# A change to a kernel

A Trainium2 kernel in raw Bass. Each change is traced through the code before it is run; then its result is given, and at the end why.

## The inputs

From the reference program:

~~~python
kernel_name = 'mk_early_fusion_d2_tok_img256_r4_7f3a3f'
~~~

The reference program's inputs, by name, type and shape:

~~~text
x: float32 [128, 1, 84, 84]
txt: float32 [128, 32, 64]
L0_tok_W: float32 [7, 64]
L0_tok_b: float32 [64]
L0_attn_c: float32 [1, 64, 64]
L0_ffn_router_w: float32 [8, 64]
L0_ffn_w1: float32 [8, 64, 64]
L0_ffn_b1: float32 [8, 64]
L0_ffn_w2: float32 [8, 64, 64]
L0_ffn_b2: float32 [8, 64]
L1_attn_Wq: float32 [64, 512]
L1_attn_Wk: float32 [64, 512]
L1_attn_Wv: float32 [64, 512]
L1_attn_Wo: float32 [512, 64]
L1_ffn_W1: float32 [64, 256]
L1_ffn_b1: float32 [256]
L1_ffn_Wg: float32 [256, 8]
L1_ffn_bg: float32 [8]
L1_ffn_Wd: float32 [8, 256, 64]
L1_ffn_bd: float32 [8, 64]
~~~

## The kernel

This version passes the check below. Parts that the changes do not touch are left out, as marked.

~~~python
import numpy as np
from contextlib import ExitStack
import concourse.bass as bass
from concourse import mybir
F32 = mybir.dt.float32
F32R = mybir.dt.float32r
ALU = mybir.AluOpType
ACT = mybir.ActivationFunctionType
AX_X = mybir.AxisListType.X
B = 128
IMG = 84
G8 = 8
T = 96
TI = G8 * G8
D = 64
NMAP = 7
NE = 8
HEADS = 8
GB = 4
GT = GB * T
NG = B // GB
CH = NE * D // 128
RING = 4
# ... lines 24 to 26 left out
HC = HID // 128
NT = GT // 128
WIDE = NE * D + NE
# ... lines 30 to 32 left out
BIAS_HIGH, BIAS_LOW = 64, 96
# ... lines 34 to 42 left out
class Norm:
    def __init__(self, sb, sem, tag, nb):
        def two(name, cols):
            return [sb(f"{tag}_{name}{i}", [T, cols], F32) for i in range(2)]
# ... lines 47 to 102 left out
def tokens(nc, sb, pb, sem, A, P):
    CB = 16
    NC = B // CB
    R = 4 * G8
    MAPS = NMAP * G8
    TILES = 4
    PT = CB // TILES
    QC = 4
    CD = D // 4
    with ExitStack() as tmp:
        def scratch(name, shape, dt=F32):
            return tmp.enter_context(nc.sbuf_tensor(name, shape, dt))
        x = [scratch(f"image{i}", [IMG, CB * IMG]) for i in range(4)]
        rows = scratch("row_filters", [IMG, R])
        cols = scratch("col_filters", [IMG, 4 * MAPS])
# ... lines 118 to 120 left out
        spread = [scratch(f"maps_spread{i}", [MAPS + 1, CB * TI]) for i in range(2)]
# ... lines 122 to 129 left out
        ps = [pb(f"tok_ps{i}", [128, 512]) for i in range(8)]
# ... lines 131 to 162 left out
        tile_parts = lambda t: [slice(0, CB)] if t < NC - 1 else [slice(0, CB // 2), slice(CB // 2, CB)]
# ... lines 164 to 167 left out
        for s in range(2):
            at = slice(s * D, (s + 1) * D)
            weights += [(P["wq_raw"][at, :], A["L1_attn_Wq"]), (P["wk_raw"][at, :], A["L1_attn_Wk"]),
                        (P["wv_raw"][at, :], A["L1_attn_Wv"]),
                        (P["router"][at, s * NE:(s + 1) * NE], A["L0_ffn_router_w"].rearrange("e d -> d e")),
                        (P["up_raw"][at, :].rearrange("p (e f) -> p e f", e=NE), w1)]
        weights += [(P["wo_raw"][:, :], A["L1_attn_Wo"].rearrange("(u h) c -> u (h c)", h=HEADS)),
                    (P["rank"][:, :], A["c_rank"]), (P["sel_raw"][:, :], A["c_sel"]),
                    (P["stack_raw"][:, :], A["c_stack"]), (P["centre"][:, :], A["c_centre"]),
                    (P["down"][:, :].rearrange("p (k c) -> p k c", k=CH),
                     A["L0_ffn_w2"].rearrange("(k two) f c -> (two f) k c", two=2)),
                    (P["up_bias"][:, :], A["L0_ffn_b1"].rearrange("(k two) f -> (two f) k", two=2))]
        weights += [(P["bias_raw"][at + i * NE:at + (i + 1) * NE, D:2 * D], A["L0_ffn_b2"]) for at in (0, GATE_COPY) for i in range(2)]
        assert len(weights) == WEIGHT_LOADS
        with nc.Block() as block:
            @block.sync
            def _(sp):
                def load(k):
# ... lines 186 to 189 left out
                    if k == 0:
                        sp.dma_start(cols[:, :], A["c_cols"]).then_inc(filters, 16)
                    sp.dma_start(halves(P["h"][TI:T, k * CB * D:(k + 1) * CB * D], CB),
                                 A["txt"][k * CB:(k + 1) * CB].rearrange("b t d -> t b d")).then_inc(text[k], 16)
                def load_toeplitz(k):
                    at = slice(k * CD * T, (k + 1) * CD * T)
                    sp.dma_start(toeplitz[:, at], A["c_toeplitz"][:, at]).then_inc(toeplitz_loaded, 16)
# ... lines 197 to 206 left out
            def _(pool):
# ... lines 208 to 210 left out
                for t in spread:
# ... lines 212 to 217 left out
                for t in range(NC):
# ... lines 219 to 224 left out
                    for at in tile_parts(t):
                        nc.gpsimd.tensor_tensor(rstd[t % 3][:, at], variance[t % 2][:, at], P["norm_consts"][0][:, at],
                                                ALU.pow).then_inc(rstd_ready, 1)
            @block.tensor
            def _(pe):
# ... lines 230 to 246 left out
                def filter_columns(k):
# ... lines 248 to 250 left out
                    for r in range(4):
                        last = nc.tensor.matmul(ps_maps[k % 2][0:MAPS, 0:128], cols[:, r * MAPS:(r + 1) * MAPS],
                                                z[k % 2][:, r * 128:(r + 1) * 128], start=(r == 0), stop=(r == 3))
                    last.then_inc(mapped, 1)
                def project(k):
# ... lines 256 to 260 left out
                    for b in range(CB):
                        s, n = b % 2, b // 2
                        last = nc.tensor.matmul(ps_tok[k % 2][s * TI:(s + 1) * TI, n * D:(n + 1) * D],
                                                spread[k % 2][:, b * TI:(b + 1) * TI], proj[:, :],
# ... lines 265 to 319 left out
            def _(act):
# ... lines 321 to 332 left out
                def spread_maps(k):
# ... lines 334 to 336 left out
                    to = spread[k % 2][0:MAPS, :].rearrange("p (n j) -> p n j", j=G8)
# ... lines 338 to 379 left out
                nc.scalar.activation(P["value"][:, :], values[:, 0:CH * D], ACT.Copy).then_inc(fold_read, 1)
            @block.vector
            def _(dve):
# ... lines 383 to 399 left out
                def scale_tile(t):
                    for n, at in enumerate(tile_parts(t)):
                        dve.wait_ge(rstd_ready, t + 1 + n)
                        nc.vector.scalar_tensor_tensor(out=some(ub, t)[:, at], in0=halves(deviation[t % 3][:, :], CB)[:, at],
                                                       scalar=float(D) ** 0.5, in1=over(rstd[t % 3][:, at], D),
# ... lines 405 to 412 left out
                for n in range(D // QC):
                    dve.wait_ge(convolved, n + 1)
                    at = hb[:, :, n * QC:(n + 1) * QC]
                    nc.vector.tensor_tensor(at, at, ps[n % 8][0:T, :].rearrange("p (c b) -> p b c", c=QC),
# ... lines 417 to 452 left out
def choice_top(nc, dve, C, P, k, logits):
    at = logits.rearrange("p (b e) -> p b e", e=NE)
    choice_step(dve, C, k, 1, nc.vector.tensor_reduce(C.top[:, :], at, axis=AX_X, op=ALU.max))
    choice_step(dve, C, k, 2, nc.vector.tensor_tensor(by_expert(C.below), at, over(C.top[:, :], NE), ALU.subtract))
    choice_first(nc, dve, C, P, k, 3, C.first)
def choice_next(nc, dve, C, P, k):
    choice_step(dve, C, k, 6, nc.vector.scalar_tensor_tensor(out=C.below[:, :], in0=C.first[:, :], scalar=NEVER,
                                                             in1=C.below[:, :], op0=ALU.mult, op1=ALU.add))
# ... lines 461 to 481 left out
def choice_turn(nc, pe, C, P, k, to):
    pe.wait_ge(C.step_done, (k + 1) * STEPS)
    for i in range(2):
        last = nc.tensor.transpose(to[:, i * T:(i + 1) * T], C.gates[k % 2][:, i * 128:(i + 1) * 128],
                                   P["ident"][0:T, 0:T])
    last.then_inc(C.turned, 1)
# ... lines 488 to 490 left out
def choice_low(nc, dve, C, k, ps):
    dve.wait_ge(C.copied, k + 1)
    nc.vector.tensor_tensor(C.low[k % 2][:, :], ps, C.high[k % 2][:, :].bitcast(F32), ALU.subtract).then_inc(C.rested, 1)
def choice_store(queue, C, P, k, quarter, part, which):
    n = QB // GB // 2
    for i in range(2):
        at = quarter * 2 * n + i * n
        queue.dma_start(P["gates"][which, at:at + n].rearrange("g e b t -> (g e b) t"),
                        part[k % 2][:, i * T:(i + 1) * T].bitcast(F32)).then_inc(P["gates_stored"][quarter], 16)
def route(nc, sb, pb, sem, A, P):
    RB = 8
# ... lines 502 to 504 left out
    PER = NRG // NQ
    WARM_UP = 8
    with ExitStack() as tmp:
        def scratch(name, shape, dt=F32):
            return tmp.enter_context(nc.sbuf_tensor(name, shape, dt))
        C = P["choice"]
# ... lines 511 to 515 left out
        high, low = ([scratch(f"ln2_{n}{i}", [128, PAIRS * T], F32R) for i in range(RING)] for n in ("high", "low"))
        router = scratch("router_centred", [128, 2 * NE])
        minus = scratch("minus_ident", [128, 128], F32R)
        ps_turn = [pb(f"route_turn{i}", [128, 512]) for i in range(2)]
        ps_logit = [pb(f"route_logit{i}", [128, 512]) for i in range(NQ)]
        ps_gates = [pb(f"route_gates{i}", [128, 512]) for i in range(2)]
# ... lines 522 to 528 left out
        stored = [sem(f"ln2_stored{i}") for i in range(RING)]
# ... lines 530 to 537 left out
        with nc.Block() as block:
            @block.vector
            def _(dve):
# ... lines 541 to 561 left out
                for t in range(NRG + 1):
                    if t < NRG:
                        moments(t)
                    if t >= 10 and t % PER == 2:
                        k = t // PER - 2
                        choice_low(nc, dve, C, k, ps_gates[k % 2][:, 0:2 * T])
# ... lines 568 to 575 left out
                    if t == 1:
                        dve.wait_ge(weights_copied, 2)
                        nc.vector.tensor_tensor(P["up_low"][:, :], ps_gates[0][:, :], P["up_high"][:, :].bitcast(F32),
# ... lines 579 to 581 left out
                choice_low(nc, dve, C, NQ - 2, ps_gates[NQ % 2][:, 0:2 * T])
            @block.scalar
            def _(act):
# ... lines 585 to 589 left out
                def copy_turned(t):
                    q, r = t % 2, t % RING
                    act.wait_ge(turned, t + 1)
                    if t >= RING:
                        act.wait_ge(stored[r], 64 * (t // RING))
# ... lines 595 to 598 left out
                def copy_rest(t):
                    q, r = t % 2, t % RING
# ... lines 601 to 606 left out
                nc.scalar.activation(P["up_high"][:, :], ps_gates[0][:, :], ACT.Copy).then_inc(weights_copied, 1)
# ... lines 608 to 626 left out
            def _(pool):
                nc.gpsimd.memset(C.half[:, :], 0.5).then_inc(C.half_set, 1)
                for t in range(NRG):
# ... lines 630 to 640 left out
                    if t == 2:
                        pool.wait_ge(loaded, 16 * WEIGHT_LOADS)
                        nc.gpsimd.memset(P["sel"][:, :].bitcast(F32), 0.0).then_inc(sel_cleared, 1)
                        nc.gpsimd.tensor_copy(P["stack_ident"][:, :], P["stack_raw"][:, :])
                    if t == 4:
                        pool.wait_ge(sel_cleared, 1)
                        nc.gpsimd.tensor_copy(P["sel"][0:2 * NE, :], P["sel_raw"][:, :]).then_inc(sel_cleared, 1)
# ... lines 648 to 659 left out
            def _(sp):
                def store_part(t, part, i):
                    to = P["xs"][i * D:(i + 1) * D, t * RB * T:(t + 1) * RB * T].rearrange(
                        "p (m s t) -> p m s t", s=2, t=T)
                    for s in range(2):
                        sp.dma_start(to[:, :, s, :].bitcast(F32),
                                     part[t % RING][s * D:(s + 1) * D, :].bitcast(F32).rearrange("p (m t) -> p m t", t=T)
                                     ).then_inc(stored[t % RING], 16)
# ... lines 668 to 682 left out
                for s in stored:
                    sp.wait_ge(s, 64 * (NRG // RING))
            @block.tensor
            def _(pe):
# ... lines 687 to 696 left out
                def deduct(t):
                    pe.wait_ge(copied, t + 1)
                    pe.wait_ge(full_copied, t + 1)
                    nc.tensor.matmul(ps_turn[t % 2][:, 0:PAIRS * T], minus[:, :], high[t % RING][:, :], start=False,
                                     stop=True, skip_group_check=True).then_inc(deducted, 1)
                def score(t):
                    pe.wait_ge(full_copied, t + 1)
                    at = ps_logit[t // PER][0:T, (t % PER) * RB * NE:(t % PER + 1) * RB * NE].rearrange(
                        "p (m n) -> p m n", m=PAIRS)
                    for m in range(PAIRS):
                        last = nc.tensor.matmul(at[:, m], full[t % 2][:, m * T:(m + 1) * T], router[:, :],
# ... lines 708 to 713 left out
                for t in range(NRG + 1):
                    if t < NRG:
                        turn(t)
                    if t == 1:
                        pe.wait_ge(weights_copied, 3)
                    if t >= 1:
                        deduct(t - 1)
                        score(t - 1)
                    if t == 8:
                        pe.wait_ge(up_split, 1)
                    if t >= 8 and t % PER == 0:
                        k = t // PER - 2
                        if k >= 2:
                            pe.wait_ge(C.rested, k - 1)
                        choice_turn(nc, pe, C, P, k, ps_gates[k % 2])
                for _ in range(WARM_UP):
                    nc.tensor.matmul(ps_logit[0][:, :], P["up_high"][:, 0:128], P["up_high"][:, :], start=True, stop=True)
def run_bodies(eng, body, first, last, steady_first, steady_last):
    assert (steady_last - steady_first + 1) % 2 == 0
    for g in range(first, steady_first):
        body(g, g % 2, g)
    with eng.Fori(0, (steady_last - steady_first + 1) // 2) as i:
        for k in range(2):
            body(i * 2 + (steady_first + k), (steady_first + k) % 2, None)
    for g in range(steady_last + 1, last + 1):
        body(g, g % 2, g)
class Half:
    def __init__(self, twice):
        self.twice = twice
    def __mul__(self, k):
        assert k % 2 == 0
        return self.twice * (k // 2)
def nth_of_parity(g, q):
    return Half(g + (2 - q))
def within(edge, shift, low=0):
    return edge is None or low <= edge - shift < NG
def at_least(edge, shift, low):
    return edge is None or edge - shift >= low
def run_rings(eng, body, first, last, steady_first, steady_last):
    assert (steady_last - steady_first + 1) % RING == 0
    for g in range(first, steady_first):
        body(g, g % RING, g)
    with eng.Fori(0, (steady_last - steady_first + 1) // RING) as i:
        for k in range(RING):
            body(i * RING + (steady_first + k), (steady_first + k) % RING, None)
    for g in range(steady_last + 1, last + 1):
        body(g, g % RING, g)
def experts(nc, sb, pb, sem, A, P):
    GH = GT // 2
    with ExitStack() as tmp:
        def scratch(name, shape, dt=F32):
            return tmp.enter_context(nc.sbuf_tensor(name, shape, dt))
        L = Norm(scratch, sem, "ln3", GB)
# ... lines 767 to 782 stand in the diff
        gated_ready = sem("ex_gated")
        downed = sem("ex_downed")
        copied = sem("ex_copied")
        turned_back = sem("ex_turned_back")
        updated = sem("ex_updated")
        turned = sem("ex_turned")
        evacuated = sem("ex_turned_copied")
        xn_stored = [sem(f"ex_xn_stored{i}") for i in range(2)]
        xt_stored = [sem(f"ex_xt_stored{i}") for i in range(2)]
        hb = halves(P["h"][:, :], B)
        h_at = lambda g: hb[:, bass.ds(g * GB, GB), :]
# ... lines 794 to 800 stand in the diff
        RUN = (-2, NG + 3, 6, NG - 3)
        WARM_UP = 6
        AHEAD = (NG - 2, NG - 1)
        with nc.Block() as block:
            @block.sync
            def _(sp):
# ... lines 807 to 817 stand in the diff
                        sp.wait_ge(gate_cleared, RING)
                        sp.wait_ge(P["gates_stored"][0], 64)
                    if within(edge, -2):
                        load(g + 2, (r + 2) % RING, edge)
                    if edge == 3:
                        sp.wait_ge(C.copied, LAST + 1)
                        choice_store(sp, C, P, LAST, LAST, C.high, 0)
                        sp.wait_ge(C.rested, LAST + 1)
                        choice_store(sp, C, P, LAST, LAST, C.low, 1)
                    if within(edge, 4):
                        sp.wait_ge(L.normed, g - 3)
                        sp.dma_start(P["xn_dram"][:, bass.ds((g - 4) * GB * D, GB * D)], xn[q][:, :]
                                     ).then_inc(xn_stored[q], 16)
                        sp.wait_ge(evacuated, g - 3)
                        to = P["xt_dram"][:, bass.ds((g - 4) * GT, GT)].rearrange("f (m s t) -> f m s t", s=2, t=T)
                        for s in range(2):
                            sp.dma_start(to[:, :, s, :], xt[q][side(s), :].rearrange("f (m t) -> f m t", t=T)
                                         ).then_inc(xt_stored[q], 16)
                    if edge in AHEAD:
                        t = edge - AHEAD[0]
                        sp.wait_ge(xt_stored[t], 32)
                        load_x(sp, P, t, t)
                    if edge == 5:
                        for k in range(1, LAST + 1):
                            sp.wait_ge(P["gates_stored"][k], 64)
                        with nc.allow_non_contiguous_dma(reason="a few small transposed weights"):
                            for dst, raw in late_loads(A, P):
                                sp.dma_start(dst, raw).then_inc(P["late_loaded"], 16)
                run_rings(sp, body, *RUN)
                for i in range(2):
                    sp.wait_ge(xn_stored[i], 16 * (NG // 2))
# ... lines 849 to 868 stand in the diff
                        pe.wait_ge(copied, g)
                    x = P["xs"][:, bass.ds(g * GT, GT)]
                    nc.tensor.matmul(ps_down[:, 0:GH], P["stack_ident"][:, :], of_half(x, 1), start=True, stop=False,
                                     skip_group_check=True)
                    nc.tensor.matmul(ps_down[:, 0:GH], P["down_bias"][:, :], of_half(gate[r][:, :], 1), start=False,
                                     stop=False, skip_group_check=True)
                    nc.tensor.matmul(ps_down[0:D, 0:GH], P["stack_ident"][:, D:2 * D], of_half(x, 0), start=False,
                                     stop=False, skip_group_check=True)
                    nc.tensor.matmul(ps_down[0:D, 0:GH], P["down_bias"][:, D:2 * D], of_half(gate[r][:, :], 0),
                                     start=False, stop=False, skip_group_check=True)
                def down(g, r, edge):
                    for c in range(CH):
                        pe.wait_ge(gated_ready, g * CH + (c + 1))
                        for s in range(2):
                            last = nc.tensor.matmul(ps_down[side(s), 0:GH], P["down"][:, c * D:(c + 1) * D],
                                                    of_half(cols(gated[r % 2], c), s), start=False, stop=(c == CH - 1),
                                                    skip_group_check=True)
                    last.then_inc(downed, 1)
                def turn_back(g, q, edge):
                    pe.wait_ge(copied, g + 1)
                    if edge == 3:
                        pe.wait_ge(C.rested, LAST + 1)
                    if at_least(edge, 5, 0):
                        pe.wait_ge(evacuated, g - 2)
                    elif at_least(edge, 3, 0):
                        pe.wait_ge(updated, g)
                    for m in range(GB // 2):
                        last = nc.tensor.transpose(ps_misc[0:T, m * 128:(m + 1) * 128],
                                                   y[q][:, m * T:(m + 1) * T], P["ident"][:, :])
                    last.then_inc(turned_back, 1)
                def turn(g, q, edge):
                    pe.wait_ge(L.normed, g + 1)
                    if within(edge, 2):
                        pe.wait_ge(updated, g + 3)
                    else:
                        pe.wait_ge(evacuated, g)
                    for m in range(GB // 2):
                        last = nc.tensor.transpose(ps_misc[:, m * T:(m + 1) * T], xn[q][:, m * 128:(m + 1) * 128],
                                                   P["ident"][0:T, 0:T])
# ... lines 908 to 928 stand in the diff
            @block.scalar
            def _(act):
                def hidden_chunk(g, c, edge):
                    n = g * CH + c
# ... lines 933 to 939 stand in the diff
                    if within(edge, 0):
                        hidden_chunk(g, 0, edge)
                        hidden_chunk(g, 1, edge)
                    if edge == 2:
                        choice_weights(nc, act, C, LAST)
                    if edge == 3:
                        act.wait_ge(P["gates_stored"][LAST - 2], 64)
# ... lines 947 to 960 stand in the diff
                            act.wait_ge(xt_stored[q], nth_of_parity(g - 6, q) * 32)
                        nc.scalar.activation(xt[q][:, :], ps_misc[:, 0:GH], ACT.Copy).then_inc(evacuated, 1)
                run_rings(act, body, *RUN)
            @block.vector
            def _(dve):
                def gate_chunk(g, q, c, edge):
                    dve.wait_ge(activated, g * CH + (c + 1))
# ... lines 968 to 974 stand in the diff
                    main, summed, scaled = (within(edge, s) for s in (0, 3, 4))
# ... lines 976 to 993 stand in the diff
                                                ps_misc[0:T, 0:GB * D].rearrange("p (b x) -> p b x", b=GB),
                                                ALU.add).then_inc(updated, 1)
                    if summed:
                        norm_power(nc, dve, L, g - 3, 1 - q)
# ... lines 998 to 1003 stand in the diff
                    if edge == 1:
                        choice_next(nc, dve, C, P, LAST)
                    if edge == 2:
                        choice_weigh(nc, dve, C, LAST)
                run_rings(dve, body, *RUN)
            @block.gpsimd
            def _(pool):
                for t in gate:
                    nc.gpsimd.memset(t[:, :].bitcast(F32), 0.0).then_inc(gate_cleared, 1)
                nc.gpsimd.memset(P["one"][:, :], 1.0).then_inc(score_split, 1)
                nc.gpsimd.tensor_copy(P["score_high"][:, :], P["score"][:, :]).then_inc(score_split, 1)
                pool.wait_ge(score_split, 2)
                nc.gpsimd.tensor_tensor(P["score_low"][:, :], P["score"][:, :], P["score_high"][:, :].bitcast(F32),
                                        ALU.subtract)
                def body(g, r, edge):
                    if within(edge, 3):
                        norm_rstd(nc, pool, L, P["norm_consts"], g - 3, 1 - r % 2)
                    if edge in AHEAD:
                        t = edge - AHEAD[0]
                        split_x(nc, pool, P, t, t)
                run_rings(pool, body, *RUN)
def late_loads(A, P):
    at = BIAS_HIGH
    loads = [(P["up2_raw"][s * D:(s + 1) * D, :], A["L1_ffn_W1"]) for s in range(2)]
    loads += [(P["down2_raw"][:, k * NE * D:(k + 1) * NE * D].rearrange("p (e c) -> p e c", e=NE),
               A["L1_ffn_Wd"][:, k * 128:(k + 1) * 128, :].rearrange("e p c -> p e c")) for k in range(HC)]
    loads += [(P["gate2_raw"][:, :].rearrange("p (k e) -> p k e", k=HC),
               A["L1_ffn_Wg"].rearrange("(k p) e -> p k e", p=128)),
              (P["up2_bias"][:, :], A["L1_ffn_b1"].rearrange("(k p) -> p k", p=128)),
              (P["gate2_bias"][:, :], A["L1_ffn_bg"].unsqueeze(0).to_broadcast([128, NE])),
              (P["bias_rows"][0][at:at + 1, :].rearrange("a (e c) -> a e c", e=NE), A["L1_ffn_bd"].unsqueeze(0)),
              (P["pick_raw"][:, :], A["c_pick"])]
    return loads
def load_x(sp, P, g, q):
    for s in range(2):
        sp.dma_start(P["x_raw"][q][s * D:(s + 1) * D, :], P["xt_dram"][:, bass.ds(g * GT, GT)]
                     ).then_inc(P["x_loaded"][q], 16)
def split_x(nc, pool, P, g, r):
    (xh, xl), x = P["x_parts"], P["x_raw"][r % 2]
    pool.wait_ge(P["x_loaded"][r % 2], nth_of_parity(g, r % 2) * 32)
    nc.gpsimd.tensor_tensor(xh[r][:, :], x, P["one"][:, :].to_broadcast([128, GT]), ALU.mult).then_inc(P["x_high"], 1)
    pool.wait_ge(P["x_high"], g + 1)
    nc.gpsimd.tensor_tensor(xl[r][:, :], x, xh[r][:, :].bitcast(F32), ALU.subtract).then_inc(P["x_low"], 1)
def attention(nc, sb, pb, sem, A, P):
    with ExitStack() as tmp:
        def scratch(name, shape, dt=F32):
            return tmp.enter_context(nc.sbuf_tensor(name, shape, dt))
        L = Norm(scratch, sem, "ln4", GB)
        S = Split(scratch, sem, "ln4", GB)
        xn = [scratch(f"ln4_out{i}", [T, GB * D]) for i in range(2)]
        x = P["x_raw"]
        xh, xl = P["x_parts"]
        xt = [scratch(f"x_tokens{i}", [T, GB * D]) for i in range(2)]
        mh, ml = ([scratch(f"xm_{n}{i}", [128, CH * GT], F32R) for i in range(2)] for n in ("high", "low"))
        attn = [scratch(f"attn{i}", [T, HEADS * T]) for i in range(GB)]
        ax = [scratch(f"attn_x{i}", [128, GB * CH * T]) for i in range(2)]
        y = [scratch(f"attn_sum{i}", [128, GT // 2]) for i in range(2)]
        ps_m = pb("at_xm", [128, 1024])
        ps_s = [pb(f"at_scores{i}", [128, 1024]) for i in range(2)]
        ps_x = [pb(f"at_ax{i}", [128, 512]) for i in range(2)]
# ... lines 1064 to 1076 left out
        updated = sem("at_updated")
        h_stored = sem("at_h_stored")
        hb = halves(P["h"][:, :], B)
        h_at = lambda g: hb[:, bass.ds(g * GB, GB), :]
        side = lambda s: slice(s * D, (s + 1) * D)
        bank = lambda i: slice(i * 512, i * 512 + GT)
        turned_out = ps_m[0:T, :].rearrange("p (m n) -> p m n", m=2)[:, :, GT:GT + 128]
# ... lines 1084 to 1088 left out
        with nc.Block() as block:
            @block.sync
            def _(sp):
                def body(g, r, edge):
# ... lines 1093 to 1096 left out
                    if within(edge, 0):
                        if at_least(edge, 0, 2):
                            sp.wait_ge(applied, (g - 1) * GB)
                        sp.dma_start(xt[q][:, :], P["xn_dram"][:, bass.ds(g * GB * D, GB * D)]
                                     ).then_inc(tokens_loaded[q], 16)
                    if within(edge, 3):
                        sp.wait_ge(updated, g - 2)
                        sp.dma_start(P["h_dram"][bass.ds((g - 3) * GB, GB)].rearrange("b t d -> t b d"),
# ... lines 1105 to 1108 left out
            def _(pe):
                def project(g, r, p, edge):
                    n = g * 2 + p
                    if p == 0:
                        pe.wait_ge(x_low, g + 1)
                        if at_least(edge, 3, 0):
                            pe.wait_ge(updated, g - 2)
# ... lines 1116 to 1124 left out
                def scores(g, r, b, edge):
                    n, q = g * GB + b, r % 2
                    if b == 0:
                        pe.wait_ge(xm_low, (g + 1) * CH)
                    if edge is None or edge * GB + b >= 2:
                        pe.wait_ge(weighed, n - 1)
                    for i, (x, m) in enumerate(((xh[r], mh[q]), (xh[r], ml[q]), (xl[r], mh[q]))):
                        for s in range(2):
                            mv = m[side(s), :].rearrange("p (k b t) -> p k b t", k=CH, b=GB)[:, :, b, :]
# ... lines 1134 to 1136 left out
                def apply(g, q, b):
# ... lines 1138 to 1140 left out
                    for s in range(2):
                        last = nc.tensor.matmul(ps_x[BANK_OF[b]][side(s), 0:CH * T], xt[q][:, b * D:(b + 1) * D],
                                                attn[b][:, s * CH * T:(s + 1) * CH * T], start=True, stop=True)
                    last.then_inc(applied, 1)
                def body(g, r, edge):
                    q, next_r = r % 2, (r + 1) % RING
                    ahead, main, mid = (within(edge, s) for s in (-1, 0, 1))
                    if main:
# ... lines 1149 to 1158 left out
                    if main:
# ... lines 1160 to 1163 left out
                    if mid:
                        pe.wait_ge(kept, g * GB)
                        for k in range(CH):
                            for s in range(2):
                                rhs = ax[1 - q][:, :].rearrange("p (m s k t) -> p m s k t", s=2, k=CH, t=T)[:, :, s, k, :]
                                last = nc.tensor.matmul(ps_x[0][side(s), 0:GT // 2], P["value"][:, k * D:(k + 1) * D],
                                                        rhs, start=(k == 0), stop=(k == CH - 1))
                        last.then_inc(summed, 1)
                    if main:
# ... lines 1173 to 1176 left out
                    if mid:
                        pe.wait_ge(copied, g)
                        pe.wait_ge(xm_low, (g + 2) * CH if ahead else NG * CH)
                        if at_least(edge, 2, 0):
                            pe.wait_ge(updated, g - 1)
# ... lines 1182 to 1185 left out
                    if within(edge, 3):
                        pe.wait_ge(S.low, g - 2)
                        if main:
# ... lines 1189 to 1194 left out
            def _(act):
                def round_projected(g, q, p, edge):
# ... lines 1197 to 1199 left out
                    for s in range(2):
                        k = 2 * p + s
                        nc.scalar.activation(mh[q][:, k * GT:(k + 1) * GT], ps_m[:, bank(s)], ACT.Copy
                                             ).then_inc(xm_high, 1)
                def weigh(g, b, edge):
# ... lines 1205 to 1207 left out
                    nc.scalar.activation(attn[b][:, :].rearrange("p (s n) -> p s n", s=2),
                                         ps_s[b % 2][0:T, :].rearrange("p (s n) -> p s n", s=2)[:, :, 0:CH * T],
                                         ACT.Sigmoid, scale=SEM).then_inc(weighed, 1)
                def body(g, r, edge):
                    q = r % 2
                    ahead, main = within(edge, -1), within(edge, 0)
                    if main:
# ... lines 1215 to 1220 left out
                    if main:
# ... lines 1222 to 1226 left out
                    if within(edge, 1):
# ... lines 1228 to 1230 left out
                        nc.scalar.activation(y[1 - q][:, :], ps_x[0][:, 0:GT // 2], ACT.Copy).then_inc(copied, 1)
                    if main:
                        weigh(g, 3, edge)
                    if within(edge, 3):
                        act.wait_ge(S.turned, g - 2)
                        nc.scalar.activation(P["xs"][:, bass.ds((g - 3) * GT, GT)], ps_x[1][:, 0:GT],
# ... lines 1237 to 1239 left out
            def _(dve):
                def rest_projected(g, q, p, edge):
                    if p == 0 and at_least(edge, 0, 2):
                        dve.wait_ge(scored, (g - 1) * GB)
                    for s in range(2):
                        k = 2 * p + s
                        dve.wait_ge(xm_high, g * CH + (k + 1))
                        at = slice(k * GT, (k + 1) * GT)
                        nc.vector.tensor_tensor(ml[q][:, at], ps_m[:, bank(s)], mh[q][:, at].bitcast(F32),
                                                ALU.subtract).then_inc(xm_low, 1)
                def keep(g, q, b):
                    dve.wait_ge(applied, g * GB + (b + 1))
                    nc.vector.tensor_copy(ax[q][:, b * CH * T:(b + 1) * CH * T],
                                          ps_x[BANK_OF[b]][:, 0:CH * T]).then_inc(kept, 1)
                def body(g, r, edge):
                    q = r % 2
                    ahead, main, mid, tail, last = (within(edge, s) for s in (-1, 0, 1, 2, 3))
                    if tail:
                        dve.wait_ge(updated, g - 1)
# ... lines 1259 to 1275 left out
                    if main:
                        keep(g, q, 0)
                        keep(g, q, 1)
                    if mid:
                        dve.wait_ge(turned_back, g)
                        at = P["h"][:, bass.ds((g - 1) * GB * D, GB * D)].rearrange("p (m n) -> p m n", m=2)
                        nc.vector.scalar_tensor_tensor(out=at, in0=turned_out, scalar=0.0, in1=at, op0=ALU.max,
                                                       op1=ALU.add).then_inc(updated, 1)
                run_rings(dve, body, *RUN)
            @block.gpsimd
            def _(pool):
# ... lines 1287 to 1290 left out
                def split_down(k):
                    at, gate_at = slice(k * WIDE, k * WIDE + NE * D), slice(k * WIDE + NE * D, (k + 1) * WIDE)
                    both(expert_inner(P["down2_high"][:, at]), expert_inner(P["down2_low"][:, at]),
# ... lines 1294 to 1313 left out
                def body(g, r, edge):
                    if at_least(edge, -2, 2) and within(edge, -2):
                        if at_least(edge, -2, RING):
                            pool.wait_ge(scored, (g - 1) * GB)
                        split_x(nc, pool, P, g + 2, (r + 2) % RING)
# ... lines 1319 to 1333 left out
def last_layer(nc, sb, pb, sem, A, P):
    with ExitStack() as tmp:
        def scratch(name, shape, dt=F32):
            return tmp.enter_context(nc.sbuf_tensor(name, shape, dt))
        hidden = scratch("hidden2", [128, HC * GT])
        hh = [scratch(f"hidden_high{i}", [128, HC * GT], F32R) for i in range(2)]
        hl = [scratch(f"hidden_low{i}", [128, HC * GT], F32R) for i in range(2)]
# ... lines 1341 to 1350 left out
        hs = [scratch(f"residual{i}", [128, NT * D]) for i in range(2)]
        ps_up = [pb(f"la_up{i}", [128, 512]) for i in range(HC)]
        ps_y = [pb(f"la_y{i}", [128, 1024]) for i in range(NT)]
        upped = sem("la_upped")
        activated = sem("la_activated")
# ... lines 1356 to 1375 left out
        cols = lambda t, c: t[:, c * GT:(c + 1) * GT]
        v3 = lambda t: t[:, :].rearrange("p (n e) -> p n e", e=NE)
        turned_at = lambda t: ps_up[t % 2][:, GT:GT + 128]
# ... lines 1379 to 1381 left out
        with nc.Block() as block:
            @block.sync
            def _(sp):
                def body(g, q, edge):
                    if within(edge, 0):
                        if at_least(edge, 0, 2):
                            sp.wait_ge(finished, g - 1)
                        sp.dma_start(tiles(hs[q]), h_tiles[:, bass.ds(g * NT, NT), :]).then_inc(loaded[q], 16)
                    if within(edge, 2):
                        sp.wait_ge(finished, g - 1)
                        sp.dma_start(out_tiles[:, bass.ds((g - 2) * NT, NT), :], tiles(y[q])).then_inc(stored[q], 16)
# ... lines 1393 to 1421 left out
            def _(pe):
                def up(g, edge):
                    for c in range(HC):
                        if at_least(edge, -1, 1):
                            pe.wait_ge(activated, g * HC + (c + 1))
                        if c == 0 and at_least(edge, 0, 1):
                            pe.wait_ge(marks_copied, g * NT - 1)
                        x = P["xs"][:, bass.ds((g + 1) * GT, GT)]
                        nc.tensor.matmul(ps_up[c][:, 0:GT], P["up2_high"][:, c * 128:(c + 1) * 128], x,
                                         start=True, stop=False)
                        nc.tensor.matmul(ps_up[c][:, 0:GT], P["up2_low"][:, c * 128:(c + 1) * 128], x,
                                         start=False, stop=True).then_inc(upped, 1)
                def down(g, q, t, edge, third):
# ... lines 1435 to 1443 left out
                    for i in (2 * third, 2 * third + 1):
                        c, factor = i // 3, i % 3
                        tokens = slice(c * GT + t * 128, c * GT + (t + 1) * 128)
# ... lines 1447 to 1454 left out
                def turn_marks(g, t, edge, up_to):
# ... lines 1456 to 1458 left out
                    pe.wait_ge(activated, up_to)
# ... lines 1460 to 1469 left out
                def body(g, q, edge):
                    main, mid = within(edge, 0), within(edge, 1)
# ... lines 1472 to 1474 left out
                    if within(edge, -1):
                        up(g, edge)
                    if main:
# ... lines 1478 to 1480 left out
                    if main:
# ... lines 1482 to 1484 left out
                    if main:
# ... lines 1486 to 1489 left out
                    if main:
# ... lines 1491 to 1500 left out
            def _(act):
                def unit(g, c, edge):
                    if at_least(edge, -1, 1):
                        act.wait_ge(low, g * HC + (c + 1))
                    act.wait_ge(upped, (g + 1) * HC + (c + 1))
                    nc.scalar.activation(cols(hidden, c), ps_up[c][:, 0:GT], ACT.Gelu,
                                         bias=P["up2_bias"][:, c:c + 1]).then_inc(activated, 1)
# ... lines 1508 to 1520 left out
                def body(g, q, edge):
                    ahead, main, mid = (within(edge, s) for s in (-1, 0, 1))
                    before = None if edge is None else edge - 1
                    def round_unit(c):
                        act.wait_ge(activated, (g + 1) * HC + (c + 1))
                        nc.scalar.activation(cols(hh[1 - q], c), cols(hidden, c), ACT.Copy).then_inc(high, 1)
# ... lines 1527 to 1540 left out
                    if main:
# ... lines 1542 to 1548 left out
                    if main:
# ... lines 1550 to 1553 left out
            def _(dve):
                def rest(g, q, c):
                    dve.wait_ge(high, g * HC + (c + 1))
                    nc.vector.tensor_tensor(cols(hl[q], c), cols(hidden, c), cols(hh[q], c).bitcast(F32),
# ... lines 1558 to 1601 left out
                def body(g, q, edge):
                    ahead, main, mid = (within(edge, s) for s in (-1, 0, 1))
# ... lines 1604 to 1606 left out
                    if main:
# ... lines 1608 to 1616 left out
                    if main:
# ... lines 1618 to 1620 left out
                    if main:
# ... lines 1622 to 1624 left out
                    if main:
                        pick(g, q, 0, edge)
                run_bodies(dve, body, *RUN)
def program(nc, A):
# ... lines 1629 to 1632 left out
    with ExitStack() as ctx:
        def sb(name, shape, dt=F32):
            return ctx.enter_context(nc.sbuf_tensor(name, shape, dt))
        def sem(name):
            return ctx.enter_context(nc.semaphore(name))
        P = dict(
            h=sb("h", [T, B * D]),
            up_high=sb("up_high", [128, NE * D], F32R), up_low=sb("up_low", [128, NE * D], F32R),
            router=sb("router", [128, 2 * NE]), stack_ident=sb("stack_ident", [128, 2 * D], F32R),
            down=sb("down", [128, CH * D]), up_bias=sb("up_bias", [128, CH]), down_bias=sb("down_bias", [128, 2 * D], F32R),
            sel=sb("sel", [128, CH * 128], F32R),
            score=sb("score", [128, HEADS * D]), score_high=sb("score_high", [128, HEADS * D], F32R),
            score_low=sb("score_low", [128, HEADS * D], F32R),
            value=sb("value", [128, CH * D]),
# ... lines 1647 to 1659 left out
        for name, shape in (("wq_raw", [128, D * HEADS]), ("wk_raw", [128, D * HEADS]), ("wv_raw", [128, D * HEADS]),
                            ("wo_raw", [D, HEADS * D]), ("up_raw", [128, NE * D]), ("sel_raw", [2 * NE, CH * 128]),
# ... lines 1662 to 1664 left out
        P["xs"] = sb("xs", [128, B * T], F32R)
# ... lines 1666 to 1668 left out
        P["x_parts"] = [[sb(f"x_{n}{i}", [128, GT], F32R) for i in range(RING)] for n in ("high", "low")]
        P["x_raw"] = [P[name][:, 0:GT] for name in ("wq_raw", "wk_raw")]
# ... lines 1671 to 1688 left out
def _constants():
# ... lines 1690 to 1700 left out
    cols = np.zeros((IMG, 4, NMAP, G8))
    for m, (r, c) in enumerate(maps):
        cols[:, r, m, :] = filt[c].T
    sel = np.zeros((2, NE, CH, 2, D))
    for e in range(NE):
        sel[:, e, e // 2, e % 2, :] = 1.0
# ... lines 1707 to 1709 left out
    return {"c_rows": rows.astype(f), "c_cols": cols.reshape(IMG, -1).astype(f), "c_ident": np.eye(128, dtype=f),
            "c_rank": np.tile(NE - np.arange(NE, dtype=f), (T, 1)), "c_stack": np.tile(np.concatenate([np.zeros((D, D)), centre], 1), (2, 1)).astype(f),
            "c_centre": np.kron(np.eye(2), centre).astype(f), "c_sel": sel.reshape(2 * NE, CH * 128).astype(f),
# ... lines 1713 to 1736 left out
~~~

## The check

Each version is built for the chip and then run in the instruction-level simulator with its race detector on. The run must end, and the outputs must be finite and agree with the reference within bounds. A version can fail by a data race, a semaphore race, a deadlock, NaN or inf, wrong values, a read of memory that it has not written, or a refusal by the build. The simulator fills memory that was never written with NaN and refuses most reads of bytes that still belong to an earlier tile.

## Change 1, to the kernel above

~~~diff
--- before.py
+++ after.py
@@ -767,16 +767,17 @@
         xn = [scratch(f"ln3_out{i}", [T, GB * D]) for i in range(2)]
         xt = [scratch(f"ln3_turned{i}", [128, GH]) for i in range(2)]
         gate = [scratch(f"gate_stage{i}", [128, GT], F32R) for i in range(RING)]
+        x_copy = [scratch(f"rounded_again{i}", [128, GT], F32R) for i in range(RING)]
         hidden = scratch("hidden", [128, CH * GT])
         gated = [scratch(f"gated{i}", [128, CH * GT]) for i in range(2)]
         y = [scratch(f"expert_sum{i}", [128, GH]) for i in range(2)]
-        ps_up = [pb(f"ex_up{i}", [128, 512]) for i in range(2)]
-        ps_gate = [pb(f"ex_gate{i}", [128, 512]) for i in range(CH)]
+        ps_up = [pb(f"ex_up{i}", [128, 512]) for i in range(CH)]
+        ps_gate = [pb(f"ex_gate{i}", [128, 512]) for i in range(2)]
         ps_down = pb("ex_down", [128, 512])
         ps_misc = pb("ex_misc", [128, 512])
         gate_cleared = sem("ex_gate_cleared")
         score_split = sem("score_split")
-        gate_loaded = [sem(f"ex_gate_loaded{i}") for i in range(RING)]
+        inputs_loaded = [sem(f"ex_inputs_loaded{i}") for i in range(RING)]
         upped = sem("ex_upped")
         gate_spread = sem("ex_gate_spread")
         activated = sem("ex_activated")
@@ -794,7 +795,7 @@
         cols = lambda t, c: t[:, c * GT:(c + 1) * GT]
         side = lambda s: slice(s * D, (s + 1) * D)
         of_half = lambda ap, s: ap.rearrange("p (m s t) -> p m s t", s=2, t=T)[:, :, s, :]
-        loads_of = lambda g, r: (g - r) * (64 // RING) + 64
+        loads_of = lambda g, r: (g - r) * (80 // RING) + 80
         C = P["choice"]
         LAST = B // QB - 1
         late_gates = ps_misc[:, 256:256 + 2 * T]
@@ -807,11 +808,13 @@
                 def load(g, r, edge):
                     if at_least(edge, -2, RING):
                         sp.wait_ge(downed, g - (RING - 1))
+                    sp.dma_start(x_copy[r][D:2 * D, :].bitcast(F32), P["xs"][0:D, bass.ds(g * GT, GT)].bitcast(F32)
+                                 ).then_inc(inputs_loaded[r], 16)
                     for at in (0, GATE_COPY):
                         for i in range(2):
                             sp.dma_start(gate[r][at + i * NE:at + (i + 1) * NE, :].bitcast(F32),
                                          P["gates"][i, bass.ds(g, 1)].rearrange("o e b t -> (o e) (b t)")
-                                         ).then_inc(gate_loaded[r], 16)
+                                         ).then_inc(inputs_loaded[r], 16)
                 def body(g, r, edge):
                     q = r % 2
                     if edge == -2:
@@ -849,20 +852,23 @@
                     sp.wait_ge(xt_stored[i], 32 * (NG // 2))
             @block.tensor
             def _(pe):
-                def up(g, c, edge):
+                def up(g, r, p, edge):
+                    if at_least(edge, 0, 1):
+                        pe.wait_ge(activated, (g - 1) * CH + 2 * p + 2)
+                    if p == 0:
+                        pe.wait_ge(inputs_loaded[r], loads_of(g, r))
+                    x = P["xs"][:, bass.ds(g * GT, GT)]
+                    at = [slice((2 * p + s) * 128, (2 * p + s + 1) * 128) for s in range(2)]
+                    for s in range(2):
+                        nc.tensor.matmul(ps_up[2 * p + s][:, 0:GT], P["up_high"][:, at[s]], x, start=True, stop=False)
+                    nc.tensor.matmul(ps_up[2 * p][:, 0:GT], P["up_low"][0:D, at[0]], x[0:D, :], start=False,
+                                     stop=True).then_inc(upped, 1)
+                    nc.tensor.matmul(ps_up[2 * p + 1][:, 0:GT], P["up_low"][D:2 * D, at[1]], x_copy[r][D:2 * D, :], start=False,
+                                     stop=True).then_inc(upped, 1)
+                def spread(g, r, c, edge):
                     if at_least(edge, 0, 1) or c >= 2:
-                        pe.wait_ge(activated, g * CH + (c - 1))
-                    x = P["xs"][:, bass.ds(g * GT, GT)]
-                    nc.tensor.matmul(ps_up[c % 2][:, 0:GT], P["up_high"][:, c * 128:(c + 1) * 128], x,
-                                     start=True, stop=False)
-                    nc.tensor.matmul(ps_up[c % 2][:, 0:GT], P["up_low"][:, c * 128:(c + 1) * 128], x,
-                                     start=False, stop=True).then_inc(upped, 1)
-                def spread(g, r, c, edge):
-                    if c == 0:
-                        pe.wait_ge(gate_loaded[r], loads_of(g, r))
-                    if at_least(edge, 0, 1):
-                        pe.wait_ge(gated_ready, (g - 1) * CH + (c + 1))
-                    nc.tensor.matmul(ps_gate[c][:, 0:GT], P["sel"][:, c * 128:(c + 1) * 128], gate[r][:, :],
+                        pe.wait_ge(gated_ready, g * CH + (c - 1))
+                    nc.tensor.matmul(ps_gate[c % 2][:, 0:GT], P["sel"][:, c * 128:(c + 1) * 128], gate[r][:, :],
                                      start=True, stop=True).then_inc(gate_spread, 1)
                 def residual(g, r, edge):
                     if at_least(edge, 1, 1):
@@ -908,21 +914,26 @@
                     last.then_inc(turned, 1)
                 def body(g, r, edge):
                     q = r % 2
-                    for c in range(CH):
-                        if c == CH // 2 and edge == 3:
-                            pe.wait_ge(updated, 1)
-                            choice_turn(nc, pe, C, P, LAST, late_gates)
-                        if c == CH // 2 and within(edge, 1):
-                            residual(g - 1, (r - 1) % RING, edge)
-                        if within(edge, 0):
-                            up(g, c, edge)
-                            spread(g, r, c, edge)
+                    if within(edge, 0):
+                        up(g, r, 0, edge)
+                    if edge == 3:
+                        pe.wait_ge(updated, 1)
+                        choice_turn(nc, pe, C, P, LAST, late_gates)
+                    if within(edge, 1):
+                        residual(g - 1, (r - 1) % RING, edge)
                     if within(edge, 2):
                         turn_back(g - 2, q, edge)
                     if within(edge, 1):
                         down(g - 1, (r - 1) % RING, edge)
+                    if within(edge, 0):
+                        spread(g, r, 0, edge)
+                        spread(g, r, 1, edge)
+                        up(g, r, 1, edge)
                     if within(edge, 4):
                         turn(g - 4, q, edge)
+                    if within(edge, 0):
+                        spread(g, r, 2, edge)
+                        spread(g, r, 3, edge)
                 for _ in range(WARM_UP):
                     nc.tensor.matmul(ps_misc[:, :], P["up_high"][:, 0:128], P["up_high"][:, :], start=True, stop=True)
                 run_rings(pe, body, *RUN)
@@ -933,7 +944,7 @@
                     act.wait_ge(upped, n + 1)
                     if at_least(edge, 0, 1):
                         act.wait_ge(gated_ready, n - 3)
-                    nc.scalar.activation(cols(hidden, c), ps_up[c % 2][:, 0:GT], ACT.Gelu,
+                    nc.scalar.activation(cols(hidden, c), ps_up[c][:, 0:GT], ACT.Gelu,
                                          bias=P["up_bias"][:, c:c + 1]).then_inc(activated, 1)
                 def body(g, r, edge):
                     q = r % 2
@@ -947,14 +958,14 @@
                         choice_high(nc, act, C, LAST, late_gates)
                     if within(edge, 3):
                         norm_square(nc, act, L, g - 3, 1 - q)
-                    if within(edge, 0):
-                        hidden_chunk(g, 2, edge)
-                        hidden_chunk(g, 3, edge)
                     if within(edge, 1):
                         act.wait_ge(downed, g)
                         if at_least(edge, 3, 0):
                             act.wait_ge(turned_back, g - 2)
                         nc.scalar.activation(y[1 - q][:, :], ps_down[:, 0:GH], ACT.Copy).then_inc(copied, 1)
+                    if within(edge, 0):
+                        hidden_chunk(g, 2, edge)
+                        hidden_chunk(g, 3, edge)
                     if within(edge, 4):
                         act.wait_ge(turned, g - 3)
                         if at_least(edge, 6, 0):
@@ -968,7 +979,7 @@
                     dve.wait_ge(gate_spread, g * CH + (c + 1))
                     if c == 0 and at_least(edge, 0, 2):
                         dve.wait_ge(downed, g - 1)
-                    nc.vector.tensor_tensor(cols(gated[q], c), cols(hidden, c), ps_gate[c][:, 0:GT],
+                    nc.vector.tensor_tensor(cols(gated[q], c), cols(hidden, c), ps_gate[c % 2][:, 0:GT],
                                             ALU.mult).then_inc(gated_ready, 1)
                 def body(g, r, edge):
                     q = r % 2
@@ -976,18 +987,16 @@
                     if summed:
                         norm_sum(nc, dve, L, h_at(g - 3), 1 - q)
                         norm_centre(nc, dve, L, h_at(g - 3), g - 3, 1 - q)
+                    if main:
+                        gate_chunk(g, q, 0, edge)
+                        gate_chunk(g, q, 1, edge)
+                    if edge == 3:
+                        choice_low(nc, dve, C, LAST, late_gates)
                     if scaled:
                         if at_least(edge, 6, 0):
                             dve.wait_ge(turned, g - 5)
                             dve.wait_ge(xn_stored[q], nth_of_parity(g - 6, q) * 16)
                         norm_scale(nc, dve, L, halves(xn[q][:, :], GB), g - 4, q)
-                    if main:
-                        gate_chunk(g, q, 0, edge)
-                        gate_chunk(g, q, 1, edge)
-                    if edge == 3:
-                        choice_low(nc, dve, C, LAST, late_gates)
-                    if main:
-                        gate_chunk(g, q, 2, edge)
                     if within(edge, 2):
                         dve.wait_ge(turned_back, g - 1)
                         nc.vector.tensor_tensor(h_at(g - 2), h_at(g - 2),
@@ -998,6 +1007,7 @@
                     if within(edge, 2):
                         dve.wait_ge(updated, g - 1)
                     if main:
+                        gate_chunk(g, q, 2, edge)
                         gate_chunk(g, q, 3, edge)
                     if edge == 0:
                         choice_top(nc, dve, C, P, LAST, P["last_logits"][:, :])
~~~

### Trace

1. The diff, hunk by hunk.
 - Buffers: `x_copy` is added (4 × [128, 384] F32R). `ps_up` goes from 2 to 4 banks and `ps_gate` from 4 to 2. `gate_loaded` becomes `inputs_loaded`.
 - `loads_of` goes from 64 to 80 per round.
 - `load`: a fifth DMA copies `xs[0:D]` into `x_copy[r][D:2*D]`.
 - PE `up` takes a pair `p`, with half-height `up_low` matmuls. `spread` uses `ps_gate[c % 2]` and waits on `gated_ready`.
 - PE `body` order is now up 0, choice_turn, residual, turn_back, down, spread 0 and 1, up 1, turn, spread 2 and 3.
 - ACT: the Gelu reads `ps_up[c]`, and chunks 2 and 3 move behind the `ps_down` copy.
 - DVE: `gate_chunk` reads `ps_gate[c % 2]`. Chunks 0 and 1 and `choice_low` move ahead of `norm_scale`, chunk 2 moves behind the update.

2. Space. PSUM is 4 + 2 + 1 + 1 = 8 banks, the same as 2 + 4 + 1 + 1. `x_copy` adds 4 × 1536 = 6144 bytes per partition. The phase scratch of `experts` that is printed is xn 2048, xt 1536, gate 6144, x_copy 6144, hidden 6144, gated 12288, y 1536, in all 35840, plus a `Norm`. The printed scratch of `attention` includes mh and ml 24576, attn 12288 and ax 12288, which is 49152 before its own equal `Norm`. Attention stays the larger phase, so the sum does not set a new peak.

3. Does the load count add up? Five DMAs × 16 = 80. For g = 0, r = 0 the wait is 80. For g = 4 it is 4 × 20 + 80 = 160, and for g = 31, r = 3 it is 28 × 20 + 80 = 640 = 8 × 80. The next load on a slot waits `downed >= g - 3`, and `down` of the older group stands behind that group's `up` wait on the PE. No two rounds of one semaphore overlap, which settles the count.

4. Is `x_copy` overwritten while it is read? `load(4)` waits `downed >= 1`. `down(0)` runs in PE body 1, after `up(0, .., 1)` in body 0, and the Trainium skill's tensor-engine page says matmuls complete in program order. Only rows D:2*D are read and only those are written, so there is no unwritten read. `xs` is complete because the route block's sync engine waits on `stored`.

5. Operands and values. Operands `up_low[0:D]` with `x[0:D]` start at partition 0. `up_low[D:2*D]` with `x_copy[r][D:2*D]` start at 64. Both pairs agree, and the two row tiles write different banks (`ps_up[2p]` and `ps_up[2p+1]`). `xs` holds a high part and a low part. The dropped product is low weight × low x, which is second order.

6. PSUM reuse. `up(g, p=0)` waits `activated >= 4(g-1)+2`, which covers the Gelu of chunks 0 and 1. `p=1` waits for 4(g-1)+4. `spread(g, 0)` waits `gated_ready >= 4g-1`, the multiply of chunk 2 of g-1, the last reader of `ps_gate[0]`. `spread(g, 1)` waits 4g, and chunks 2 and 3 wait 4g+1 and 4g+2. Each bank's last reader is named.

7. Steady trip, g = 10, for cycles.
 - PE: up 0 needs activated 38 (ACT body 9). residual and turn_back(8) need copied 9 (ACT body 9). down(9) needs gated_ready 40 (end of DVE body 9). spread 0 and 1 follow.
 - turn(6) needs updated 9. DVE body 10 reaches that update after gate chunks 0 and 1, which need gate_spread 42, already issued before turn. spread 2 and 3 then need 41 and 42, also there.
 - DVE chunks 2 and 3 come after the update, ACT chunks 2 and 3 after the copy, which needs downed 10.
 - No wait in the printed lines points forward in a loop on this trip.

8. First trips. Body 0: up 0, spread 0 and 1 without waits, up 1, spread 2 after gated_ready 1. DVE runs chunks 0 to 3 and `choice_top`. Body 1: down(0) needs gated_ready 4, then ACT copies on downed 1. Body 2: turn_back(0) needs copied 1 and no `updated` wait. The DVE updates group 0, runs chunks 2 and 3 and then `choice_weigh`. At the end of body 2, `gate_spread` is 12 and `updated` is 1.

9. Body 3 carries the special waits, so the question is whether the moved spreads still feed them. PE body 3:
 - `up(3, 3, 0)` needs activated 10, which is there.
 - `edge == 3`: `updated >= 1` is met, and `choice_turn` writes `late_gates`.
 - `residual(2)` needs copied 2, given by ACT body 2.
 - `turn_back(1)` waits `copied >= 2`. Then `if edge == 3: pe.wait_ge(C.rested, LAST + 1)`.
 - Only behind it come `down(2)` and `spread(3, 3, 0)`, the instruction that raises `gate_spread` to 13.

10. Who raises `C.rested` to LAST + 1? Only `choice_low` increments it. In `route` it is called once for each earlier quarter, the last being `NQ - 2`. The remaining call is `choice_low(nc, dve, C, LAST, late_gates)` in DVE body 3. With the new order that call stands behind `gate_chunk(g, q, 0, edge)` and `gate_chunk(g, q, 1, edge)`. Chunk 0 contains `dve.wait_ge(gate_spread, g * CH + (c + 1))`, which is 3 × 4 + 1 = 13.

11. The chain closes on itself. The DVE waits for gate_spread 13, which the PE issues after `turn_back(1)`. The PE waits in `turn_back(1)` for C.rested, which the DVE issues after gate chunk 1. `gate_spread` is incremented only in `spread`. Both bodies are unrolled at edge 3, because `RUN` starts its steady part at 6. Each queue is in order, so nothing passes the waits. The old PE order issued all four spreads before `turn_back`, with 0 and 1 before `choice_turn`, so this cycle is new.

12. The other engines cannot break it. ACT body 3 runs chunks 0 and 1 on upped 14 and `choice_high` on the turned gates, then stops at `downed >= 3`, since `down(2)` is behind the PE's wait. The sync engine can pass `C.copied` but stops at `C.rested`. Neither increments `gate_spread` or `rested`.

13. Weighing. Loads, banks, reuse and precision all hold in the printed lines. The cycle at edge 3 between `C.rested` and `gate_spread` is met on every schedule and is static. The forecast is a deadlock between PE and DVE in body 3 of `experts`.

Verdict before the run: it deadlocks (chance of passing: 3 in 100).

### Result

The version deadlocked.

~~~text
DeadlockException: Deadlock detected!
simulate(): machine quiescent with 11 timeline(s) still parked — deadlock:
  Core 0: PE waits for DVE, DVE waits for PE.
  The program has branches, so an instruction said to be still to come may never run.
  Core 0: PE is stuck at I-2233 (EventSemaphore, just before kernel.py:902): choice_gates_rested (Sem156) is 3 and must be >= 4. DVE I-3213 (TensorTensor, kernel.py:493) would add 1, but comes 4 instructions after I-3207, where DVE is stuck.
  Core 0: DVE is stuck at I-3207 (EventSemaphore, just before kernel.py:982): ex_gate_spread (Sem193) is 12 and must be >= 13. PE I-2249 (Matmult, kernel.py:871) would add 1, but comes 11 instructions after I-2233, where PE is stuck; 35 more instructions would add to it.
  Core 0: ACT is stuck at I-2850 (EventSemaphore, just before kernel.py:965): ex_downed (Sem196) is 2 and must be >= 3. PE I-2247 (Matmult, kernel.py:889) would add 1, but comes 10 instructions after I-2233, where PE is stuck; 9 more instructions would add to
~~~

## Trying a fix

Steps 9 to 11 found this fault: PE stands in `turn_back(1)` with Sem156 at 3 of 4, and DVE stands in `gate_chunk` with Sem193 at 12 of 13. One repair is to raise `C.rested` before that wait. Moving `choice_low` keeps the new PE order and the bank guard.

~~~diff
--- before.py
+++ after.py
@@ -988,9 +988,9 @@
                         norm_sum(nc, dve, L, h_at(g - 3), 1 - q)
                         norm_centre(nc, dve, L, h_at(g - 3), g - 3, 1 - q)
+                    if edge == 3:
+                        choice_low(nc, dve, C, LAST, late_gates)
                     if main:
                         gate_chunk(g, q, 0, edge)
                         gate_chunk(g, q, 1, edge)
-                    if edge == 3:
-                        choice_low(nc, dve, C, LAST, late_gates)
                     if scaled:
                         if at_least(edge, 6, 0):
~~~

`choice_low` now needs only `C.copied`. ACT reaches `choice_high` after its chunks 0 and 1, which need upped 14 and gated_ready 10, and PE's `choice_turn` precedes `turn_back(1)`. So `C.rested` reaches 4, `down(2)` finds gated_ready 12, and the spreads raise `gate_spread` to 14. No count or space changes. The remaining risk is a later fault that the early stop hid, such as a race in the steady loop or in a left-out line; the printed waits show none. Chance of passing: 88 in 100.

The patched version passed the check.

The run confirms that DVE now passes body 3 and that no hidden fault stopped the check; the patched version was not run on a chip. It cures the cycle by order alone and keeps the change's PE order. In body 3 it gives up nothing that this PE order allowed: spreads 0 and 1 of group 3 stand behind the `C.rested` wait, so gate chunks 0 and 1 cannot run before `choice_low`. The lines of `choice_high` are left out, so that it raises `C.copied` rests on the run and not on printed code. Issuing spreads 0 and 1 before `turn_back` at edge 3 would be another place to mend, untested.

## Why change 1 failed

An in-order queue must not wait on an increment that stands, on another queue, behind a wait which only its own later instructions release. The rule comes from the code and the message. Before the change the spreads that DVE's chunks 0 and 1 needed were issued ahead of the `turn_back` wait, so DVE's order was harmless.

A chip would hang too: the debugging page of the Trainium skill names unsatisfiable semaphore waits as a hang cause. Not run on a chip.

The trace in hindsight. The forecast of a deadlock was right. Steps 9 to 11 decided it, and the message gives the same pair of waits. Step 12's ACT stop at `downed >= 3` is confirmed as well. Step 2 formed no full space total because the `Norm` lines and others are left out; the build produced a program that ran, which settles space. The pass of the patched version, with the same PE order, supports steps 3 to 8 within the check. It does not settle them for a chip.

To carry over. When a pipelined loop body is reordered on in-order engines, walk the steady trip and also each unrolled edge trip that has its own extra waits. For every wait there, check that its producer does not stand behind a wait that the consumer's later instructions must release.
